# A change to a kernel

A Trainium2 kernel in raw Bass. Each change is traced through the code before it is run; then its result is given, and at the end why.

## The inputs

From the reference program:

~~~python
kernel_name = 'mk_adaln_d1_jaxref_r8_39fba8'
_drawn_inputs = setup_inputs
def setup_inputs(seed: int=0):
    np.random.seed(seed)
    _w = jnp.asarray
    def _L0_attn_setup():
        import jax, jax.numpy as jnp
        import numpy as np
        N_HEADS = 16
        def _alibi_causal_mask(T, n_heads, dtype):
            slopes = (1.0 / jnp.power(2.0, jnp.arange(1, n_heads + 1, dtype=dtype)))[:, None, None]
            idx = jnp.arange(T)
            rel = (idx[None, :] - idx[:, None]).astype(dtype)
            alibi = jnp.tril(rel)
            causal = jnp.where(idx[None, :] > idx[:, None], -jnp.inf, 0.0).astype(dtype)
            return (alibi + causal)[None, :, :] * slopes
        key = jax.random.key(seed)
        ks = jax.random.split(key, 5)
        B, T, C = (2, 256, 128)
        scale = 0.02
        return {'x': jax.random.normal(ks[0], (B, T, C), dtype=jnp.float32), 'W_attn': jax.random.normal(ks[1], (C, 3 * C), dtype=jnp.float32) * scale, 'b_attn': jax.random.normal(ks[2], (3 * C,), dtype=jnp.float32) * scale, 'W_proj': jax.random.normal(ks[3], (C, C), dtype=jnp.float32) * scale, 'b_proj': jax.random.normal(ks[4], (C,), dtype=jnp.float32) * scale}
    _L0_attn_in = _L0_attn_setup()
    def _L0_ffn_setup():
        import jax, jax.numpy as jnp
        import numpy as np
        B, S, D, F_DIM, E, TOPK = (2, 128, 128, 512, 8, 2)
        key = jax.random.key(seed)
        k0, k1, k2, k3 = jax.random.split(key, 4)
        hidden_states = jax.random.normal(k0, (B, S, D), dtype=jnp.float32)
        router_w = jax.random.normal(k1, (E, D), dtype=jnp.float32) * 0.02
        w1 = jax.random.normal(k2, (E, F_DIM, D), dtype=jnp.float32) * 0.02
        w2 = jax.random.normal(k3, (E, D, F_DIM), dtype=jnp.float32) * 0.02
        expert_scale = jnp.ones((E,), dtype=jnp.float32)
        return {'hidden_states': hidden_states, 'router_w': router_w, 'w1': w1, 'w2': w2, 'expert_scale': expert_scale}
    _L0_ffn_in = _L0_ffn_setup()
    _L0_c = _w((lambda *s: np.random.randn(*s).astype(np.float32) * 0.05)(1, 128))
    _L0_wmod = _w((lambda *s: np.random.randn(*s).astype(np.float32) * 0.05)(128, 6 * 128) * 128 ** (-0.5))
    _d = {'L0_attn_x': _L0_attn_in['x'], 'L0_attn_W_attn': _L0_attn_in['W_attn'], 'L0_attn_b_attn': _L0_attn_in['b_attn'], 'L0_attn_W_proj': _L0_attn_in['W_proj'], 'L0_attn_b_proj': _L0_attn_in['b_proj'], 'L0_ffn_router_w': _L0_ffn_in['router_w'], 'L0_ffn_w1': _L0_ffn_in['w1'], 'L0_ffn_w2': _L0_ffn_in['w2'], 'L0_ffn_expert_scale': _L0_ffn_in['expert_scale'], 'L0_c': _L0_c, 'L0_wmod': _L0_wmod}
    _x0 = _d['L0_attn_x']
    _d['L0_attn_x'] = jax.random.normal(jax.random.fold_in(jax.random.key(seed), 1), (1, 2048, 128), dtype=_x0.dtype)
    del _x0
    return _d
def setup_inputs(seed=0):
    import zlib
    import numpy as np
    out = dict(_drawn_inputs(seed))
    spreads = {'L0_ffn_expert_scale': (1.0, 0.6)}
    factors = {'L0_attn_W_attn': 8.0,
     'L0_attn_b_attn': 8.0,
     'L0_attn_W_proj': 8.0,
     'L0_attn_b_proj': 8.0,
     'L0_ffn_router_w': 7.208,
     'L0_ffn_w1': 6.346,
     'L0_ffn_w2': 6.311,
     'L0_c': 5.332,
     'L0_wmod': 5.65}
    for name, (base, spread) in spreads.items():
        noise = np.random.default_rng([zlib.crc32(name.encode()), seed]).standard_normal(out[name].shape)
        drawn = base * np.exp(spread * noise) if base else spread * noise
        out[name] = jnp.asarray(drawn.astype(out[name].dtype))
    for name, factor in factors.items():
        out[name] = (out[name] * factor).astype(out[name].dtype)
    return out
~~~

## The kernel

This version passes the check below. Parts that the changes do not touch are left out, as marked.

~~~python
from contextlib import ExitStack
import numpy as np
import concourse.bass as bass
from concourse import mybir
T, C, H, D = 2048, 128, 16, 8
P = 128
NT = T // P
CW = 512
NC_ = T // CW
TPC = CW // P
HG = 4
G = H // HG
E, F, TOPK = 8, 512, 2
FC = F // P
EPS = 1e-5
BIG = -1e30
PAIRS = HG // 2
HALF = P // 2
PRODUCTS = 6
ALIBI0 = PRODUCTS * D
MAX0 = ALIBI0 + 4
ROWS1, ROWS2 = MAX0, MAX0 + 3
STEPS = [(j, kbs) for j in range(NC_) for kbs in [[kb] for kb in range(TPC * j)] + [[TPC * j], [TPC * j + 1, TPC * j + 3], [TPC * j + 2]]]
NSTEP = len(STEPS)
START = [[s[0] for s in STEPS].index(j) for j in range(NC_)] + [NSTEP]
def task_rows(j, c):
    return [(r,) for r in range(TPC)] if c < j else [(0, 1), (2,), (3,)]
TASKS = [(j, c, rs, b) for j in range(NC_) for c in range(j + 1) for rs in task_rows(j, c) for b in range(PAIRS)]
NTASK = len(TASKS)
TSTART = [[t[0] for t in TASKS].index(j) for j in range(NC_)] + [NTASK]
SETTLE = 2
AHEAD = 7
LEAD = NTASK - TSTART[NC_ - 1] + SETTLE + AHEAD
RING1, RING2 = 4, 3
SLOTS = 2
def width(j, sb):
    return CW - P * max(0, sb - TPC * j)
def value_parts(j, kbs):
    parts, at_ = [], 0
    for kb in kbs:
        w = width(j, kb)
        for c in range(CW - w, CW, P):
            parts.append((kb, at_ + c - (CW - w), c, c + P))
        at_ += w
    halves = []
    for piece in (parts[:len(parts) // 2], parts[len(parts) // 2:]):
        joined = []
        for kb, a, c0, c1 in piece:
            if joined and joined[-1][0] == kb:
                joined[-1] = (kb, joined[-1][1], joined[-1][2], c1)
            else:
                joined.append((kb, a, c0, c1))
        halves.append(joined)
    return halves
VALUE_PARTS = [value_parts(j, kbs) for j, kbs in STEPS]
PASS2 = [HG * sum(width(j, kb) for kb in kbs) for j, kbs in STEPS]
def plan(first):
    if first:
        knots = [(PAIRS * START[j], TSTART[j + 1] + SETTLE + AHEAD) for j in range(NC_)] + [(PAIRS * NSTEP, NTASK + LEAD)]
        knots[1:1] = [(PAIRS, TSTART[2] + SETTLE)]
    else:
        knots = [(0, LEAD), (PAIRS * NSTEP, NTASK + LEAD)]
    rows_ = []
    for p in range(NSTEP):
        row = []
        for b in range(PAIRS):
            x = PAIRS * p + b + 1
            for (x0, y0), (x1, y1) in zip(knots, knots[1:]):
                if x0 <= x <= x1:
                    want = y0 + (y1 - y0) * (x - x0) // (x1 - x0)
            row.append(want)
        rows_.append(row)
    return rows_
PLAN = {first: plan(first) for first in (True, False)}
def turns(p, first, last):
    found = []
    for u in range(2 * NC_ if not last else NC_):
        end = TSTART[u % NC_ + 1] + NTASK * (u // NC_)
        if first and u == 0:
            at = -1
        elif end + SETTLE <= (0 if first else LEAD):
            continue
        else:
            steps = [q for q in range(NSTEP) if PLAN[first][q][-1] >= end + SETTLE]
            if not steps:
                continue
            at = steps[0]
        if at == p:
            found.append(u)
    return found
COPY_AT = {START[1]: 0, START[2]: 1, START[3]: 2, NSTEP: 3}
UNITS = [(g, j) for j in range(NC_) for g in range(G)]
NORM_AT = [17, 17, 18, 18, 19, 20, 21, 21, 23, 23, 24, 25, 27, 28, 29]
PROJECT = {22: 0, 26: 1, 30: 2}
RESIDUAL = {p + 1: c for p, c in PROJECT.items()}
TURN = {25: 0, 29: 1, 33: 2}
HIGH = {26: 0, 30: 1, 34: 2}
LOGITS = {27: 0, 31: 1, 35: 2}
ROUTE = {32: 0, 33: 1, 34: 2, 35: 3}
ROUTE_EXP = {33: 0, 34: 1}
W1_AT = [2, 4, 6, 8, 10, 12, 14, 16]
W2_AT = W1_AT
WEIGHTS_AT = NSTEP
LAST_WAY = {2: "project", 3: "turn", 4: "logits"}
def take(e, s, n):
    e.wait_ge(s, n)
    e.sem_inc(s, -n)
class Own:
    def __init__(self, e, s):
        self.e, self.s, self.n = e, s, 0
    def inc(self, ins):
        self.n += 1
        ins.then_inc(self.s, 1)
        return self.n
    def wait(self, n=None):
        self.e.wait_ge(self.s, self.n if n is None else n)
    def reset(self):
        self.wait()
        self.e.sem_inc(self.s, -self.n)
        self.n = 0
def build(nc, a):
    fp32, bf16, fp32r = mybir.dt.float32, mybir.dt.bfloat16, mybir.dt.float32r
    ALU, ACT, AX = mybir.AluOpType, mybir.ActivationFunctionType, mybir.AxisListType
    ds = bass.ds
    with ExitStack() as ctx:
        def sb(name, shape, dt=fp32):
            return ctx.enter_context(nc.sbuf_tensor(name, shape, dt))
        def under(name, shape, dt=fp32):
            with nc.sbuf_tensor(name, shape, dt) as t:
                return t
        def sem(name):
            return ctx.enter_context(nc.semaphore(name))
# ... lines 133 to 140 left out
        ccol = sb("ccol", [P, 1])
        probs = under("probs", [P, 2, HG, CW])
        hs_lo = sb("hs_lo", [P, 2, FC, CW], fp32r)
        early = probs[:, :, :, :].rearrange("p k h t -> p (k h t)")
# ... lines 145 to 168 left out
        v_all = xn
        v_cur = sb("v_cur", [P, NT, HG, 32])
        w1T = under("w1T_sb", [P, E * F])
        w1_lo = sb("w1_lo", [P, E * F], fp32r)
        w2T = under("w2T_sb", [P, E * FC, C])
        w2_lo = sb("w2_lo", [P, E * FC, C], fp32r)
        aug0 = under("aug0", [P, 2, PAIRS, T], bf16)
        w2_hi = sb("w2_hi", [P, E * FC, C], fp32r)
        aug1 = under("aug1", [P, 2, PAIRS, T], bf16)
        hs_hi = sb("hs_hi", [P, 2, FC, CW], fp32r)
        q_aug, k_aug = ([x[:, k, :, :] for x in (aug0, aug1)] for k in range(2))
        part = sb("part", [P, 2, TPC * HG, NC_])
        nmax = sb("nmax", [P, 2, TPC, HG])
        nres = sb("nres", [P, 2, TPC, HG])
# ... lines 183 to 193 left out
        yn = sb("yn", [P, G * T])
# ... lines 195 to 207 left out
        b1 = ctx.enter_context(nc.psum_tensor("b1", [P, RING1, CW], fp32))
        b2 = ctx.enter_context(nc.psum_tensor("b2", [P, RING2, CW], fp32))
        pv = ctx.enter_context(nc.psum_tensor("pv", [P, CW], fp32))
        q_dram = nc.dram_tensor("q_scratch", (P, PRODUCTS, T), bf16, kind="Internal").ap()
        comb_dram = nc.dram_tensor("comb_scratch", (NT, E, P), fp32, kind="Internal").ap()
        k_dram = nc.dram_tensor("k_scratch", (P, PRODUCTS, T), bf16, kind="Internal").ap()
# ... lines 214 to 225 left out
        aug_in, aug_free, const_in = sem("aug_in"), sem("aug_free"), [sem("const_in0"), sem("const_in1")]
        s1_ready, s1_free = sem("s1_ready"), sem("s1_free")
        nmax_s, nmp_s = sem("nmax_s"), sem("nmp_s")
        s2_ready, exp_done = sem("s2_ready"), sem("exp_done")
        rows_s, rows_in = sem("rows_s"), [sem("rows_in0"), sem("rows_in1")]
        pv_done, yT_s, yn_s = sem("pv_done"), sem("yT_s"), sem("yn_s")
# ... lines 232 to 246 left out
        block = ctx.enter_context(nc.Block())
        def load_stack(e, g, buf, c0, c1, done):
            t0, t1 = c0 * CW, c1 * CW
            for half in range(2):
                rows_ = slice(HALF * half, HALF * half + ALIBI0)
                for aug, dram in ((q_aug, q_dram), (k_aug, k_dram)):
                    src = dram.rearrange("(g b s d) p t -> g s (d p) b t", b=PAIRS, s=2, d=D)
                    e.dma_start(aug[buf][rows_, :, t0:t1], src[g, half, :, :, t0:t1]).then_inc(done, 16)
        def load_alibi(e, g, buf, done):
            for half in range(2):
                rows_ = slice(HALF * half + ALIBI0, HALF * half + MAX0)
                for k, aug in enumerate((q_aug, k_aug)):
                    src = a["alibi"][k].rearrange("r (g b s) t -> g s r b t", b=PAIRS, s=2)
                    e.dma_start(aug[buf][rows_, :, :], src[g, half]).then_inc(done, 16)
        def send_rows(e, u, buf, halves=(0, 1)):
            t0 = (u % NC_) * CW
            for half in halves:
                for b in range(PAIRS):
                    row, n = HALF * half + MAX0, 3 * (PAIRS * half + b)
                    e.dma_start(q_aug[buf][row:row + 3, b, t0:t0 + CW], rows[n:n + 3, u % 2, :]).then_inc(rows_in[u % 2], 16)
        def unit_y(n):
            g, j = UNITS[n]
            return yn[:, g * T + j * CW:g * T + j * CW + CW]
        def shared(u, first):
            return first and u < NC_
        @block.sync
        def _(sp):
# ... lines 274 to 283 left out
            def constant_rows(k):
                load_alibi(sp, k, k, const_in[k])
                for half in range(2):
                    sp.dma_start(k_aug[k][HALF * half + MAX0:HALF * half + ROWS2, :, :], a["ones3"][:, 0:PAIRS, :]).then_inc(const_in[k], 16)
            constant_rows(0)
            for c in range(NC_ + 1):
# ... lines 290 to 299 left out
                if c:
                    sp.wait_ge(piece_out[c - 1], 6 * 16)
                    load_stack(sp, 0, 0, c - 1, c, aug0_in[c - 1])
            def group(g, first, last):
                for p in range(-1, NSTEP):
                    if first and p == 0:
                        constant_rows(1)
                        for dst, src in ((rwT[:, :], a["rwT"]), (tri8[:, :, :], a["tri8"]), (scale_bc[:, :], a["scale"].to_broadcast([P, E]))):
                            sp.dma_start(dst, src).then_inc(late_in, 16)
                    if p == (START[1] if first else 0) and not last:
                        take(sp, aug_free, 1)
                        load_stack(sp, g + 1, (g + 1) % 2, 0, NC_, aug_in)
                        if not first:
                            load_alibi(sp, g + 1, (g + 1) % 2, aug_in)
                    for u in turns(p, first, last):
                        take(sp, rows_s, 1)
                        send_rows(sp, u, (g + u // NC_) % 2, (0,) if shared(u, first) else (0, 1))
# ... lines 317 to 322 left out
            def store_weights(k):
                sp.wait_ge(ct_s, k + 1)
                n = slice(2 * TPC * k, 2 * TPC * (k + 1))
                sp.dma_start(comb_dram[n, :, :].rearrange("n e p -> (n e) p"), combT[:, :]).then_inc(ct_out, 16)
                sp.wait_ge(ct_out, 16 * (k + 1))
            def load_weights(c, first):
                for e in range(E):
                    if not first:
                        take(sp, cb_used, 1)
                    src = comb_dram[ds(c * TPC, TPC), e, :].unsqueeze(0).to_broadcast([P, TPC, P])
                    sp.dma_start(combB[e].rearrange("p (n t) -> p n t", n=TPC), src).then_inc(cb_in[e], 16)
            def store_output(c):
                take(sp, out_s, 1)
                sp.dma_start(o_v[:, ds(c * TPC, TPC), :], x_sb[:, ds(c * TPC, TPC), :]).then_inc(stored, 16)
            store_weights(0)
            load_weights(0, True)
            load_weights(1, False)
            store_output(0)
            store_weights(1)
            with sp.Fori(2, NC_) as c:
                load_weights(c, False)
                store_output(c - 1)
            store_output(NC_ - 1)
            sp.wait_ge(stored, 16 * NC_)
        @block.tensor
        def _(pe):
            mm = nc.tensor.matmul
            pe.wait_ge(wmod_in, 16)
            pe.wait_ge(silu_c, 1)
            for n, m in enumerate((0, 1, 3, 4)):
                last = mm(b1[:, 3, n:n + 1], wmod[:, m * C:(m + 1) * C], sil[:, :], start=True, stop=True)
            last.then_inc(mod_ps, 1)
            pe.wait_ge(w_in, 4 * 16)
            def turn_tokens(c, out, done):
                for i in range(TPC):
                    last = nc.tensor.transpose(out[:, i * P:(i + 1) * P], xn[:, TPC * c + i, :], ident[:, :])
                last.then_inc(done, 1)
            def turn_early(c):
                pe.wait_ge(xn_s, c + 1)
                if c >= 2:
                    pe.wait_ge(hT_s, c - 1)
                turn_tokens(c, b2[:, c % 2, :], xT_ps)
            turn_early(0)
            for c in range(NC_):
# ... lines 367 to 379 left out
                if c == 0:
                    pe.wait_ge(silbc_s, 1)
                    pe.wait_ge(modc_s, 1)
                    for n, m in enumerate((2, 5)):
                        last = mm(b1[:, 3, n * C:(n + 1) * C], silbc[:, :], wmod[:, m * C:(m + 1) * C], start=True, stop=True)
                    last.then_inc(gate_ps, 1)
# ... lines 386 to 388 left out
            def banks(c):
                return (b1[:, 0, :], b1[:, 1, :], b1[:, 2, :]) if c < NC_ - 1 else (pv[:, :], b2[:, 2, :], pv[:, :])
            def project(c, i):
                if i == 0:
# ... lines 393 to 397 left out
                for g in range(G):
                    last = mm(banks(c)[0][:, i * C:(i + 1) * C], yn[:, g * T + t:g * T + t + P], wproj[:, g, :], start=(g == 0), stop=(g == G - 1))
                if i == TPC - 1:
                    last.then_inc(pj_ps, 1)
            def turn_late(c):
                pe.wait_ge(xn_s, NC_ + c + 1)
                if 0 < c < NC_ - 1:
                    pe.wait_ge(hT_s, NC_ + c)
                turn_tokens(c, banks(c)[1], xT_ps)
            def logits(c):
                pe.wait_ge(hT_s, NC_ + c + 1)
                pe.wait_ge(late_in, 5 * 16)
                if 0 < c < NC_ - 1:
                    pe.wait_ge(lraw_s, c)
                for i in range(TPC):
                    t = (TPC * c + i) * P
                    last = mm(banks(c)[2][:, i * E:(i + 1) * E], hT[:, t:t + P], rwT[:, :], start=True, stop=True)
                last.then_inc(lg_ps, 1)
            def turn_weights(k):
                pe.wait_ge(comb_s, k + 1)
                out = b1[:, 3, :] if k == 0 else pv[:, :]
                nc.tensor.transpose(out[0:2 * TPC * E, 0:P], comb[:, 2 * TPC * k:2 * TPC * (k + 1), :], ident[:, :]).then_inc(ct_ps, 1)
            def group(g, first, last):
                n_task = [0]
                at = [0 if first else LEAD]
                freed = []
                n_exp = [0]
                def mask_out(pair, at_, table, cols):
                    for h, (c0, c1) in enumerate(cols):
                        for half in range(2):
                            k = slice(HALF * half, HALF * half + HALF)
                            ins = mm(pair[half][:, at_ + c0:at_ + c1], identh[k, h, :], table[k, h, c0:c1], start=False, stop=True, skip_group_check=True)
                    return ins
                def pass1(upto):
                    while at[0] < upto:
                        k = at[0]
                        j, c, rs, b = TASKS[k % NTASK]
                        buf = (g + k // NTASK) % 2
                        if first and k < NTASK and k == TSTART[j]:
                            pe.wait_ge(aug0_in[j], 4 * 16)
                        if first and k == 0:
                            pe.wait_ge(const_in[0], 6 * 16)
                        if k == NTASK:
                            take(pe, aug_in, (4 if first else 8) * 16)
                            if first:
                                pe.wait_ge(const_in[1], 6 * 16)
                        n_task[0] += 1
                        pe.wait_ge(s1_free, n_task[0])
                        pair = [b1[:, 2 * (k % SLOTS) + half, :] for half in range(2)]
                        at_ = 0
                        for r in rs:
                            w = (r + 1) * P if c == j else CW
                            for half in range(2):
                                n = slice(HALF * half, HALF * half + ROWS1)
                                t = j * CW + r * P
                                ins = mm(pair[half][:, at_:at_ + w], q_aug[buf][n, b, t:t + P], k_aug[buf][n, b, c * CW:c * CW + w], start=True, stop=True)
                            if c == j:
                                ins = mask_out(pair, at_ + r * P, maskQ, ((0, P), (HALF, P)))
                            at_ += w
                        ins.then_inc(s1_ready, 1)
                        at[0] += 1
                def turn(u):
                    take(pe, nmp_s, 1)
                    slot = len(freed) % RING2
                    wait_slot(0)
                    out = b2[0:3 * HG, slot, 0:CW // 2].bitcast(bf16)
                    for i in range(TPC):
                        last_ = nc.tensor.transpose(out[:, i * P:(i + 1) * P], nmp[:, u % 2, i, :, :], identb[:, :])
                    last_.then_inc(s2_ready, 1)
                    freed.append(None)
                def wait_slot(ahead):
                    k = len(freed) + ahead - RING2
                    if k >= 0:
                        if freed[k] is None:
                            k += 1
                        pe.wait_ge(*freed[k])
                def value_part(kb, hh, at_, c0, c1, step_):
                    j = STEPS[step_][0]
                    return mm(pv[32 * hh:32 * hh + 32, c0:c1], v_cur[:, kb, hh, :], probs[:, step_ % 2, hh, at_:at_ + c1 - c0],
                              start=(kb == 0 and c0 == 0), stop=(step_ + 1 == START[j + 1]), skip_group_check=True)
                def value_products(p, b):
                    j, kbs = STEPS[p - 1]
                    if b == 0:
                        pe.wait_ge(exp_done, HG * p)
                        if kbs[0] == 0 and (g or j):
                            pe.wait_ge(yT_s, NC_ * g + j)
                        if kbs[0] == TPC * j:
                            take(pe, v_ready, 1)
                    for n, (kb, at_, c0, c1) in enumerate(VALUE_PARTS[p - 1][b]):
                        for hh in range(HG):
                            ins = value_part(kb, hh, at_, c0, c1, p - 1)
                            if b == 0 and n == 0 and hh == 0 and (p - 1 == 0 or (p - 1 - START[3] in (4, 8, 12))):
                                ins.then_inc(v_used, 1)
                    if b == PAIRS - 1:
                        ins.then_inc(pv_done, 1)
                def scores(p, b):
                    j, kbs = STEPS[p]
                    for half in range(2):
                        wait_slot(half)
                    pair = [b2[:, (len(freed) + half) % RING2, :] for half in range(2)]
                    at_ = 0
                    for kb in kbs:
                        w = width(j, kb)
                        done = []
                        for half in range(2):
                            n = slice(HALF * half, HALF * half + ROWS2)
                            done.append(mm(pair[half][:, at_:at_ + w], k_aug[g % 2][n, b, kb * P:kb * P + P], q_aug[g % 2][n, b, (j + 1) * CW - w:(j + 1) * CW],
                                           start=True, stop=True))
                        if kb >= TPC * j:
                            done = [mask_out(pair, at_, maskT, ((0, HALF), (0, P)))]
                        at_ += w
                    done[-1].then_inc(s2_ready, 2)
                    for half in range(2):
                        n_exp[0] += 1
                        freed.append((exp_done, n_exp[0]))
                def step(p):
                    if p == 0:
                        for u in turns(-1, first, last):
                            pass1(TSTART[u + 1] + SETTLE)
                            turn(u)
                            pass1(TSTART[u + 1] + SETTLE + AHEAD)
                    if p < NSTEP:
                        j, kbs = STEPS[p]
                        for b in range(PAIRS):
                            if p == START[j] and b == 0:
                                take(pe, rows_in[j % 2], HG * 16)
                            scores(p, b)
                            pass1(min(PLAN[first][p][b], NTASK) if last else PLAN[first][p][b])
                            if p >= 1 and p - 1 not in START[first:NC_]:
                                value_products(p, b)
                            elif p >= 1 and b == PAIRS - 1:
                                for half in range(PAIRS):
                                    value_products(p, half)
                            if last and p in PROJECT:
                                if p == min(PROJECT) and b == 0:
                                    assert at[0] == NTASK
                                    pe.wait_ge(s1_free, n_task[0] + SLOTS)
                                for half in range(2):
                                    project(PROJECT[p], 2 * b + half)
                        for u in turns(p, first, last):
                            turn(u)
                    if last:
                        for way, do in ((TURN, turn_late), (LOGITS, logits)):
                            if p in way:
                                do(way[p])
                        if p == WEIGHTS_AT:
                            turn_weights(0)
                    if p == NSTEP:
                        for b in range(PAIRS):
                            value_products(p, b)
                for p in range(NSTEP + 1):
                    step(p)
                pe.sem_inc(s1_free, -n_task[0])
                pe.sem_inc(exp_done, -n_exp[0])
            pe.sem_inc(aug_free, 1)
            group(0, True, False)
            pe.sem_inc(aug_free, 1)
            group(1, False, False)
            pe.sem_inc(aug_free, 1)
            group(2, False, False)
            group(3, False, True)
            pe.wait_ge(late_in, 5 * 16)
            pe.wait_ge(w1_s, E)
            pe.wait_ge(hlo_s, NC_ - 1)
            pe.wait_ge(lraw_s, NC_ - 1)
            pe.sem_inc(lo_s, RING1)
            pe.sem_inc(y_free, 2)
            def turn_back():
                take(pe, acc_s, 1)
                for i in range(TPC):
                    last = nc.tensor.transpose(b2[:, 2, i * P:(i + 1) * P], acc[:, i * P:(i + 1) * P], ident[:, :])
                last.then_inc(back_s, 1)
            def chunk(t0, number):
                def down(e):
                    pe.wait_ge(lo_s, RING1 + FC * (e + 1))
                    pe.wait_ge(y_free, e + 1)
                    if number == 0:
                        pe.wait_ge(w2_pool, e + 1)
                    for f in range(FC):
                        n = e * FC + f
                        for k, (w, h) in enumerate(((w2_hi, hs_hi), (w2_hi, hs_lo), (w2_lo, hs_hi))):
                            last = mm(b2[:, e % 2, :], w[:, n, :], h[:, e % 2, f, :], start=(f == 0 and k == 0), stop=(f == FC - 1 and k == 2))
                    last.then_inc(y_ready, 1)
                for e in range(E):
                    if number == 0 and e in LAST_WAY:
                        {"project": lambda c: [project(c, i) for i in range(TPC)], "turn": turn_late, "logits": logits}[LAST_WAY[e]](NC_ - 1)
                    for f in range(FC):
                        n = e * FC + f
                        pe.wait_ge(lo_s, n + 1)
                        if number == 0 and n == RING1 - 1:
                            pe.wait_ge(ct_s, 1)
                        hi, lo = w1_hi[:, n * P:(n + 1) * P], w1_lo[:, n * P:(n + 1) * P]
                        mm(b1[:, n % RING1, :], hi, h_hi[:, ds(t0, CW)], start=True, stop=False)
                        mm(b1[:, n % RING1, :], hi, h_lo[:, ds(t0, CW)], start=False, stop=False)
                        mm(b1[:, n % RING1, :], lo, h_hi[:, ds(t0, CW)], start=False, stop=True).then_inc(up_ready, 1)
                    if e:
                        down(e - 1)
                    elif number != 0:
                        turn_back()
                down(E - 1)
                pe.sem_inc(lo_s, -E * FC)
                pe.sem_inc(y_free, -E)
            chunk(0, 0)
            pe.wait_ge(hlo_s, NC_)
# ... lines 602 to 607 left out
        def _(dve):
            own = Own(dve, dve_s)
            own.inc(nc.vector.memset(ones[:, :], 1.0))
            def statistics(c, setup=False):
                if setup:
                    dve.wait_ge(x_in[c], 16)
# ... lines 614 to 620 left out
            def scale_tokens(c):
                dve.wait_ge(rstd_s, NC_ + c + 1)
                for n in range(TPC * c, TPC * (c + 1)):
                    last = nc.vector.tensor_scalar(xn[:, n, :], x_sb[:, n, :], mv[:, n, 0:1], rstd[:, n:n + 1], ALU.subtract, ALU.mult)
                last.then_inc(xn_s, 1)
# ... lines 626 to 636 left out
            def biased_values(c):
                dve.wait_ge(v_ps, c + 1)
                nc.vector.tensor_tensor(v_all[:, TPC * c:TPC * (c + 1), :], b1[:, 2, :].rearrange("p (b c) -> p b c", b=TPC),
                                        bv_bc[:, None, :].to_broadcast([P, TPC, C]), ALU.add).then_inc(v_s, 1)
# ... lines 641 to 667 left out
            def norm(n):
                g, j = UNITS[n]
                dve.wait_ge(yT_s, NC_ * g + j + 1)
                if n >= 4:
                    dve.wait_ge(yn_s, n - 3)
# ... lines 673 to 678 left out
            mine = Own(dve, dve_g)
            def group(first, last):
                n_task, at = 0, 0 if first else LEAD
                for p in range(-1, NSTEP + 1):
                    upto = PLAN[first][p][-1] if 0 <= p < NSTEP else 0
                    if last:
                        upto = min(upto, NTASK)
                        for way, do in ((RESIDUAL, residual), (LOGITS, keep_logits), (ROUTE, lambda part_: route(0, part_))):
                            if p in way:
                                do(way[p])
                        for n in range(len(NORM_AT)):
                            if p == NORM_AT[n]:
                                norm(n)
                        if p == WEIGHTS_AT:
                            keep_weights(0)
                    while at < upto:
                        k = at % NTASK
                        j, c, rs, b = TASKS[k]
                        n_task += 1
                        dve.wait_ge(s1_ready, n_task)
                        slot, at_ = 2 * (k % SLOTS), 0
                        for r in rs:
                            w = (r + 1) * P if c == j else CW
                            dst = part[:, j % 2, :, c].rearrange("p (r s b) -> p r s b", s=2, b=PAIRS)[:, r, :, b]
                            ins = nc.vector.tensor_reduce(dst, b1[:, slot:slot + 2, at_:at_ + w], AX.X, ALU.max)
                            at_ += w
                        ins.then_inc(s1_free, 1)
                        at += 1
                        if k + 1 == TSTART[j + 1]:
                            mine.inc(nc.vector.memset(tick[:, 0:1], 0.0))
                            mine.wait()
                            nc.vector.tensor_reduce(nmax[:, j % 2, :, :].rearrange("p r h -> p (r h)"), part[:, j % 2, :, 0:j + 1], AX.X, ALU.max,
                                                    negate=True).then_inc(nmax_s, 1)
                dve.sem_inc(s1_ready, -n_task)
                mine.reset()
            V = nc.vector
            def step(ins):
                own.inc(ins)
                own.wait()
            def residual(c):
                dve.wait_ge(pj_ps, c + 1)
                xc = x_sb[:, TPC * c:TPC * (c + 1), :]
                o = (pv[:, :] if c == NC_ - 1 else b1[:, 0, :]).rearrange("p (b c) -> p b c", b=TPC)
                V.tensor_tensor(xc, o, xc, ALU.add).then_inc(x2_s, 1)
                dve.wait_ge(x2_s, c + 1)
                statistics(c)
                scale_tokens(c)
            def keep_logits(c):
                dve.wait_ge(lg_ps, c + 1)
                o = (pv if c == NC_ - 1 else b1[:, 2, :])[:, 0:TPC * E].rearrange("p (n e) -> p n e", e=E)
                V.tensor_copy(lraw[:, TPC * c:TPC * (c + 1), :], o).then_inc(lraw_s, 1)
                if c < NC_ - 1:
                    dve.wait_ge(hhi_s, c + 1)
                t = slice(CW * c, CW * (c + 1))
                V.tensor_tensor(h_lo[:, t], hT[:, t], h_hi[:, t].bitcast(fp32), ALU.subtract).then_inc(hlo_s, 1)
# ... lines 734 to 770 left out
            def keep_weights(k):
                dve.wait_ge(ct_ps, k + 1)
                V.tensor_copy(combT[:, :], (b1[:, 3, :] if k == 0 else pv[:, :])[0:2 * TPC * E, 0:P]).then_inc(ct_s, 1)
            dve.wait_ge(mask_in, 7 * 16)
            group(True, False)
# ... lines 776 to 789 left out
            def chunk(t_last, number):
                def add(e):
                    take(dve, cb_in[e], 16)
                    dve.wait_ge(y_ready, e + 1)
                    V.tensor_tensor(acc[:, :] if e == 0 else tmp, b2[:, e % 2, :], combB[e], ALU.mult).then_inc(y_free, 1)
                    mine.inc(V.memset(tick[:, 0:1], 0.0))
                    mine.wait()
                    if e == 0:
                        V.memset(tick[:, 3:4], 0.0).then_inc(cb_used, 1)
                    else:
                        V.tensor_tensor(acc[:, :], acc[:, :], tmp, ALU.add).then_inc(cb_used, 1)
                        mine.inc(V.memset(tick[:, 1:2], 0.0))
                        mine.wait()
                for e in range(E):
                    for f in range(FC):
                        n = e * FC + f
                        dve.wait_ge(hs_ready, n + 1)
                        V.tensor_tensor(hs_lo[:, e % 2, f, :], probs[:, e % 2, f, :], hs_hi[:, e % 2, f, :].bitcast(fp32), ALU.subtract).then_inc(lo_s, 1)
                    if e:
                        add(e - 1)
                    elif number != 0:
                        finish(t_last)
                    if number == 0:
                        if e == 1:
                            residual(NC_ - 1)
                        if e == 3:
                            keep_logits(NC_ - 1)
                            route(1, 0)
                        if e == 5:
                            route(1, 1)
                    if number == 1 and e in (2, 6):
                        route(1, 2 + (e == 6))
                add(E - 1)
                V.memset(tick[:, 4:5], 0.0).then_inc(acc_s, 1)
                dve.sem_inc(y_ready, -E)
                dve.sem_inc(hs_ready, -E * FC)
                mine.reset()
            chunk(None, 0)
# ... lines 828 to 833 left out
        def _(act):
            for dst, src, done in ((ccol[:, :], a["ccol"], c_in), (wmod[:, :], a["wmod"], wmod_in)):
                act.dma_start(dst, src).then_inc(done, 16)
            act.wait_ge(c_in, 16)
            nc.scalar.activation(sil[:, :], ccol[:, :], ACT.Silu).then_inc(silu_c, 1)
            own = Own(act, act_s)
            def features(c, k):
                act.wait_ge(xT_ps, NC_ * k + c + 1)
                turned_ = b2[:, c % 2, :] if k == 0 else b1[:, 1, :] if c < NC_ - 1 else b2[:, 2, :]
                for dst in (hT, h_hi)[:1 if k == 0 or c < NC_ - 1 else 2]:
                    last = nc.scalar.activation(dst[:, c * CW:(c + 1) * CW], turned_, ACT.Identity,
                                                bias=modc[:, 2 * k:2 * k + 1], scale=modc[:, 2 * k + 1:2 * k + 2])
                last.then_inc(hT_s, 1)
            def scale_tokens(c):
                act.wait_ge(rstd_s, c + 1)
                for n in range(TPC * c, TPC * (c + 1)):
                    last = nc.scalar.activation(xn[:, n, :], x_sb[:, n, :], ACT.Identity, bias=nmr[:, n:n + 1], scale=rstd[:, n:n + 1])
                last.then_inc(xn_s, 1)
            scale_tokens(0)
            act.wait_ge(modc_s, 1)
            act.wait_ge(bqk_s, 1)
            features(0, 0)
            scale_tokens(1)
            for c in range(NC_):
                for n in range(2):
                    act.wait_ge(qk_ps, 2 * c + n + 1)
                    if c:
                        act.wait_ge(piece_s, 2 * (c - 1) + n + 1)
                    if c >= 2 and n == 0:
                        act.wait_ge(piece_out[c - 2], 6 * 16)
                    for dst in (q32[:, n, :], pieces[:, c % 2, n, 0, :]):
                        last = nc.scalar.activation(dst, b1[:, n, :], ACT.Identity, bias=bqk[:, n:n + 1], scale=D ** -0.5 if n == 0 else 1.0)
                    last.then_inc(q32_s, 1)
                if c + 1 < NC_:
                    features(c + 1, 0)
                for n in range(2):
                    act.wait_ge(res_s, 2 * c + n + 1)
                    nc.scalar.activation(pieces[:, c % 2, n, 1, :], res[:, n, :], ACT.Copy).then_inc(piece2_s, 1)
                if c + 2 < NC_:
                    scale_tokens(c + 2)
            def route_exp(k, b):
                n = slice(2 * TPC * k, 2 * TPC * (k + 1))
                if b == 0:
                    act.wait_ge(lg_s, k + 1)
                    nc.scalar.activation(pr[:, n, :], lg[:, n, :], ACT.Exp).then_inc(pe_s, 1)
                else:
                    act.wait_ge(d_s, k + 1)
                    nc.scalar.activation(wtop[:, 1, n], wtop[:, 0, n], ACT.Exp).then_inc(ed_s, 1)
            def group(g, first, last):
                n2 = 0
                def turned(u, n2):
                    act.wait_ge(s2_ready, n2)
                    copy = nc.scalar.activation(rows[:, u % 2, :], b2[0:3 * HG, (n2 - 1) % RING2, 0:CW // 2].bitcast(bf16), ACT.Copy)
                    if shared(u, first):
                        own.inc(copy)
                        own.wait()
                        act.sem_inc(rows_s, 1)
                        send_rows(act, u, 0, (1,))
                    else:
                        copy.then_inc(rows_s, 1)
                for u in turns(-1, first, last):
                    n2 += 1
                    turned(u, n2)
                for p in range(NSTEP + 1):
                    if p < NSTEP:
                        w = PASS2[p] // HG
                        if p >= 2:
                            act.wait_ge(pv_done, p - 1)
                        for hh in range(HG):
                            n2 += 1
                            act.wait_ge(s2_ready, n2)
                            nc.scalar.activation(probs[:, p % 2, hh, 0:w], b2[:, (n2 - 1) % RING2, 0:w], ACT.Exp).then_inc(exp_done, 1)
                        for u in turns(p, first, last):
                            n2 += 1
                            turned(u, n2)
                    if last and p in TURN:
                        features(TURN[p], 1)
                    if last and p in ROUTE_EXP:
                        route_exp(0, ROUTE_EXP[p])
                    if p in COPY_AT:
                        j = COPY_AT[p]
                        act.wait_ge(pv_done, p)
                        nc.scalar.activation(yn[:, g * T + j * CW:g * T + j * CW + CW], pv[:, :], ACT.Copy).then_inc(yT_s, 1)
                act.sem_inc(s2_ready, -n2)
                act.sem_inc(pv_done, -NSTEP)
            group(0, True, False)
            group(1, False, False)
            group(2, False, False)
            group(3, False, True)
            def chunk(number):
                for n in range(E * FC):
                    e, f = divmod(n, FC)
                    if number == 0 and f == 0 and LAST_WAY.get(e) == "turn":
                        features(NC_ - 1, 1)
                    act.wait_ge(up_ready, n + 1)
                    for dst in (probs, hs_hi):
                        last = nc.scalar.activation(dst[:, e % 2, f, :], b1[:, n % RING1, :], ACT.Silu)
                    last.then_inc(hs_ready, 1)
                    if number in (0, 1) and n == 5 * FC - 1:
                        route_exp(1, number)
                act.sem_inc(up_ready, -E * FC)
            chunk(0)
            chunk(1)
            with act.Fori(2, NC_):
                chunk(None)
        @block.gpsimd
        def _(pool):
            own = Own(pool, pool_s)
            norms = [0]
            def deviation(c, setup=False):
                norms[0] += 1
                pool.wait_ge(var_s, norms[0])
# ... lines 946 to 948 left out
                if setup:
# ... lines 950 to 953 left out
                    nc.gpsimd.tensor_scalar(nmr[:, n], nmr[:, n], -1.0, None, ALU.mult).then_inc(rstd_s, 1)
                else:
                    nc.gpsimd.tensor_tensor(rstd[:, n], rstd[:, n], neg_half[:, 0:TPC], ALU.pow).then_inc(rstd_s, 1)
            own.inc(nc.gpsimd.memset(neg_half[:, :], -0.5))
# ... lines 958 to 974 left out
            def values(q, g):
                b = slice(TPC * q, TPC * (q + 1))
                src = v_all[:, b, ds(g * HG * D, HG * D)].rearrange("p b (h d) -> p b h d", d=D)
                nc.gpsimd.tensor_copy(v_cur[:, b, :, 0:D], src).then_inc(v_ready, 1)
            for q in range(3):
# ... lines 980 to 991 left out
            def normal(n):
                take(pool, rT_s, 1)
                nc.gpsimd.tensor_tensor(unit_y(n), unit_y(n), yB[n % 4].rearrange("p b q -> p (b q)"), ALU.mult).then_inc(yn_s, 1)
            def group(g, first, last):
                for p in range(-1, NSTEP + 1):
                    for u in turns(p, first, last):
                        cut_maxima(u)
                    if p == 1:
                        take(pool, v_used, 1)
                        values(3, g)
                    if last and p in RESIDUAL:
                        deviation(RESIDUAL[p])
                    for n in range(len(NORM_AT) if last else 0):
                        if p == NORM_AT[n]:
                            normal(n)
                    for q in range(3):
                        if p == START[3] + TPC * (q + 1) + 1:
                            take(pool, v_used, 1)
                            if not last:
                                values(q, g + 1)
                    if last and p in HIGH:
                        c = HIGH[p]
                        pool.wait_ge(hT_s, NC_ + c + 1)
                        t = slice(CW * c, CW * (c + 1))
                        nc.gpsimd.tensor_copy(h_hi[:, t], hT[:, t]).then_inc(hhi_s, 1)
                    if g == G - 2 and p in W1_AT:
                        e = W1_AT.index(p)
                        if e == 0:
                            pool.wait_ge(late_in, 5 * 16)
                        w = slice(e * F, (e + 1) * F)
                        own.inc(nc.gpsimd.tensor_copy(w1_hi[:, w], w1T[:, w]))
                        own.wait()
                        nc.gpsimd.tensor_tensor(w1_lo[:, w], w1T[:, w], w1_hi[:, w].bitcast(fp32), ALU.subtract).then_inc(w1_s, 1)
                    if last and p in W2_AT:
                        e = W2_AT.index(p)
                        n = slice(e * FC, (e + 1) * FC)
                        own.inc(nc.gpsimd.tensor_copy(w2_hi[:, n, :], w2T[:, n, :]))
                        own.wait()
                        nc.gpsimd.tensor_tensor(w2_lo[:, n, :], w2T[:, n, :], w2_hi[:, n, :].bitcast(fp32), ALU.subtract).then_inc(w2_pool, 1)
                mine.reset()
# ... lines 1032 to 1037 left out
def kernel(L0_attn_x, L0_attn_W_attn, L0_attn_b_attn, L0_attn_W_proj, L0_attn_b_proj, L0_ffn_router_w, L0_ffn_w1, L0_ffn_w2,
# ... lines 1039 to 1076 left out
    aps = {n: nc.dram_tensor(f"in_{n}", v.shape, mybir.dt.from_np(v.dtype), kind="ExternalInput").ap() for n, v in arrays.items()}
    aps["out"] = nc.dram_tensor("out_0", (T, C), mybir.dt.float32, kind="ExternalOutput").ap()
# ... lines 1079 to 1082 left out
~~~

## The check

Each version is built for the chip and then run in the instruction-level simulator with its race detector on. The run must end, and the outputs must be finite and agree with the reference within bounds. A version can fail by a data race, a semaphore race, a deadlock, NaN or inf, wrong values, a read of memory that it has not written, or a refusal by the build. The simulator fills memory that was never written with NaN and refuses most reads of bytes that still belong to an earlier tile.

## Change 1, to the kernel above

~~~diff
--- before.py
+++ after.py
@@ -28,9 +28,8 @@
 TASKS = [(j, c, rs, b) for j in range(NC_) for c in range(j + 1) for rs in task_rows(j, c) for b in range(PAIRS)]
 NTASK = len(TASKS)
 TSTART = [[t[0] for t in TASKS].index(j) for j in range(NC_)] + [NTASK]
-SETTLE = 2
-AHEAD = 7
-LEAD = NTASK - TSTART[NC_ - 1] + SETTLE + AHEAD
+SETTLE, AHEAD = 4, 4
+SETTLE0, AHEAD0 = 2, 7
 RING1, RING2 = 4, 3
 SLOTS = 2
 def width(j, sb):
@@ -54,17 +53,19 @@
     return halves
 VALUE_PARTS = [value_parts(j, kbs) for j, kbs in STEPS]
 PASS2 = [HG * sum(width(j, kb) for kb in kbs) for j, kbs in STEPS]
+PASSED = [sum(PASS2[:p]) for p in range(NSTEP + 1)]
+LEAD = max(TSTART[j + 1] + SETTLE + AHEAD - NTASK * PASSED[START[j]] // PASSED[NSTEP] for j in range(NC_))
 def plan(first):
     if first:
-        knots = [(PAIRS * START[j], TSTART[j + 1] + SETTLE + AHEAD) for j in range(NC_)] + [(PAIRS * NSTEP, NTASK + LEAD)]
-        knots[1:1] = [(PAIRS, TSTART[2] + SETTLE)]
+        knots = [(PASSED[START[j]], TSTART[j + 1] + SETTLE0 + AHEAD0) for j in range(NC_)] + [(PASSED[NSTEP], NTASK + LEAD)]
+        knots[1:1] = [(PASSED[1], TSTART[2] + SETTLE0)]
     else:
-        knots = [(0, LEAD), (PAIRS * NSTEP, NTASK + LEAD)]
+        knots = [(0, LEAD), (PASSED[NSTEP], NTASK + LEAD)]
     rows_ = []
     for p in range(NSTEP):
         row = []
         for b in range(PAIRS):
-            x = PAIRS * p + b + 1
+            x = PASSED[p] + PASS2[p] * (b + 1) // PAIRS
             for (x0, y0), (x1, y1) in zip(knots, knots[1:]):
                 if x0 <= x <= x1:
                     want = y0 + (y1 - y0) * (x - x0) // (x1 - x0)
@@ -75,20 +76,19 @@
 def turns(p, first, last):
     found = []
     for u in range(2 * NC_ if not last else NC_):
-        end = TSTART[u % NC_ + 1] + NTASK * (u // NC_)
+        settled = TSTART[u % NC_ + 1] + NTASK * (u // NC_) + (SETTLE0 if first and u < NC_ else SETTLE)
         if first and u == 0:
             at = -1
-        elif end + SETTLE <= (0 if first else LEAD):
+        elif settled <= (0 if first else LEAD):
             continue
         else:
-            steps = [q for q in range(NSTEP) if PLAN[first][q][-1] >= end + SETTLE]
+            steps = [q for q in range(NSTEP) if PLAN[first][q][-1] >= settled]
             if not steps:
                 continue
             at = steps[0]
         if at == p:
             found.append(u)
     return found
-COPY_AT = {START[1]: 0, START[2]: 1, START[3]: 2, NSTEP: 3}
 UNITS = [(g, j) for j in range(NC_) for g in range(G)]
 NORM_AT = [17, 17, 18, 18, 19, 20, 21, 21, 23, 23, 24, 25, 27, 28, 29]
 PROJECT = {22: 0, 26: 1, 30: 2}
@@ -417,11 +417,11 @@
                 pe.wait_ge(comb_s, k + 1)
                 out = b1[:, 3, :] if k == 0 else pv[:, :]
                 nc.tensor.transpose(out[0:2 * TPC * E, 0:P], comb[:, 2 * TPC * k:2 * TPC * (k + 1), :], ident[:, :]).then_inc(ct_ps, 1)
+            freed = []
+            n_exp = [0]
             def group(g, first, last):
                 n_task = [0]
                 at = [0 if first else LEAD]
-                freed = []
-                n_exp = [0]
                 def mask_out(pair, at_, table, cols):
                     for h, (c0, c1) in enumerate(cols):
                         for half in range(2):
@@ -476,17 +476,18 @@
                     return mm(pv[32 * hh:32 * hh + 32, c0:c1], v_cur[:, kb, hh, :], probs[:, step_ % 2, hh, at_:at_ + c1 - c0],
                               start=(kb == 0 and c0 == 0), stop=(step_ + 1 == START[j + 1]), skip_group_check=True)
                 def value_products(p, b):
-                    j, kbs = STEPS[p - 1]
+                    g_, q = (g, p - 1) if p else (g - 1, NSTEP - 1)
+                    j, kbs = STEPS[q]
                     if b == 0:
-                        pe.wait_ge(exp_done, HG * p)
-                        if kbs[0] == 0 and (g or j):
-                            pe.wait_ge(yT_s, NC_ * g + j)
+                        pe.wait_ge(exp_done, HG * (NSTEP * g_ + q + 1))
+                        if kbs[0] == 0 and (g_ or j):
+                            pe.wait_ge(yT_s, NC_ * g_ + j)
                         if kbs[0] == TPC * j:
                             take(pe, v_ready, 1)
-                    for n, (kb, at_, c0, c1) in enumerate(VALUE_PARTS[p - 1][b]):
+                    for n, (kb, at_, c0, c1) in enumerate(VALUE_PARTS[q][b]):
                         for hh in range(HG):
-                            ins = value_part(kb, hh, at_, c0, c1, p - 1)
-                            if b == 0 and n == 0 and hh == 0 and (p - 1 == 0 or (p - 1 - START[3] in (4, 8, 12))):
+                            ins = value_part(kb, hh, at_, c0, c1, q)
+                            if b == 0 and n == 0 and hh == 0 and (q == 0 or (q - START[3] in (4, 8, 12))):
                                 ins.then_inc(v_used, 1)
                     if b == PAIRS - 1:
                         ins.then_inc(pv_done, 1)
@@ -513,9 +514,9 @@
                 def step(p):
                     if p == 0:
                         for u in turns(-1, first, last):
-                            pass1(TSTART[u + 1] + SETTLE)
+                            pass1(TSTART[u + 1] + SETTLE0)
                             turn(u)
-                            pass1(TSTART[u + 1] + SETTLE + AHEAD)
+                            pass1(TSTART[u + 1] + SETTLE0 + AHEAD0)
                     if p < NSTEP:
                         j, kbs = STEPS[p]
                         for b in range(PAIRS):
@@ -523,9 +524,9 @@
                                 take(pe, rows_in[j % 2], HG * 16)
                             scores(p, b)
                             pass1(min(PLAN[first][p][b], NTASK) if last else PLAN[first][p][b])
-                            if p >= 1 and p - 1 not in START[first:NC_]:
+                            if p not in START:
                                 value_products(p, b)
-                            elif p >= 1 and b == PAIRS - 1:
+                            elif (p or g) and b == 0:
                                 for half in range(PAIRS):
                                     value_products(p, half)
                             if last and p in PROJECT:
@@ -542,13 +543,12 @@
                                 do(way[p])
                         if p == WEIGHTS_AT:
                             turn_weights(0)
-                    if p == NSTEP:
+                    if last and p == NSTEP:
                         for b in range(PAIRS):
                             value_products(p, b)
                 for p in range(NSTEP + 1):
                     step(p)
                 pe.sem_inc(s1_free, -n_task[0])
-                pe.sem_inc(exp_done, -n_exp[0])
             pe.sem_inc(aug_free, 1)
             group(0, True, False)
             pe.sem_inc(aug_free, 1)
@@ -879,8 +879,10 @@
                 else:
                     act.wait_ge(d_s, k + 1)
                     nc.scalar.activation(wtop[:, 1, n], wtop[:, 0, n], ACT.Exp).then_inc(ed_s, 1)
-            def group(g, first, last):
-                n2 = 0
+            def copy_values(g, j):
+                act.wait_ge(pv_done, NSTEP * g + START[j + 1])
+                nc.scalar.activation(yn[:, g * T + j * CW:g * T + j * CW + CW], pv[:, :], ACT.Copy).then_inc(yT_s, 1)
+            def group(g, first, last, n2):
                 def turned(u, n2):
                     act.wait_ge(s2_ready, n2)
                     copy = nc.scalar.activation(rows[:, u % 2, :], b2[0:3 * HG, (n2 - 1) % RING2, 0:CW // 2].bitcast(bf16), ACT.Copy)
@@ -897,9 +899,11 @@
                 for p in range(NSTEP + 1):
                     if p < NSTEP:
                         w = PASS2[p] // HG
-                        if p >= 2:
-                            act.wait_ge(pv_done, p - 1)
+                        if NSTEP * g + p >= 2:
+                            act.wait_ge(pv_done, NSTEP * g + p - 1)
                         for hh in range(HG):
+                            if p in START and (p or g) and hh == HG // 2:
+                                copy_values(*((g, START.index(p) - 1) if p else (g - 1, NC_ - 1)))
                             n2 += 1
                             act.wait_ge(s2_ready, n2)
                             nc.scalar.activation(probs[:, p % 2, hh, 0:w], b2[:, (n2 - 1) % RING2, 0:w], ACT.Exp).then_inc(exp_done, 1)
@@ -910,16 +914,13 @@
                         features(TURN[p], 1)
                     if last and p in ROUTE_EXP:
                         route_exp(0, ROUTE_EXP[p])
-                    if p in COPY_AT:
-                        j = COPY_AT[p]
-                        act.wait_ge(pv_done, p)
-                        nc.scalar.activation(yn[:, g * T + j * CW:g * T + j * CW + CW], pv[:, :], ACT.Copy).then_inc(yT_s, 1)
-                act.sem_inc(s2_ready, -n2)
-                act.sem_inc(pv_done, -NSTEP)
-            group(0, True, False)
-            group(1, False, False)
-            group(2, False, False)
-            group(3, False, True)
+                if last:
+                    copy_values(g, NC_ - 1)
+                return n2
+            n2 = group(0, True, False, 0)
+            n2 = group(1, False, False, n2)
+            n2 = group(2, False, False, n2)
+            group(3, False, True, n2)
             def chunk(number):
                 for n in range(E * FC):
                     e, f = divmod(n, FC)
~~~

### Trace

1. The hunks, in order.
 - Constants: `SETTLE, AHEAD = 4, 4`, with `SETTLE0, AHEAD0 = 2, 7` for group 0.
 - `PASSED`, `LEAD`, `plan`: the first-pass schedule is now spaced by exponential work.
 - `turns`: the threshold uses SETTLE0 or SETTLE. `COPY_AT` goes away.
 - PE: `freed` and `n_exp` span all groups. This affects the b2 ring slots and `exp_done`.
 - `value_products`: global counts, and a group's last step moves into the next group. It touches pv, probs, `v_ready`, `v_used`, `pv_done` and `yT_s`.
 - `step`: chunk-start steps run both value halves at b == 0; the tail at NSTEP remains only for `last`. The `exp_done` reset is removed.
 - ACT: `copy_values` between exponentials 1 and 2 of a chunk-start step; global `n2` and `pv_done`; resets removed.

2. Tables. Steps per chunk are 4j+3, so `START` = [0, 3, 10, 21, 36]. `TSTART` = [0, 6, 20, 42, 72] and NTASK = 72. `PASSED` at the starts is 0, 5120, 18432, 39936, 69632. The LEAD candidates are 14-0, 28-5, 50-19 and 80-41, giving 14, 23, 31, 39. LEAD = 39 and a group ends at 111.

3. Could two turns share a step, so that `freed[k + 1]` is None too?
 - Group 0 thresholds are 22, 44, 74, 82, 96. The plan meets 22 at p=0, 44 before p=10, 74 at p=18, 82 at p=21 and 96 at p=28. Thresholds 118 and 148 exceed 111.
 - Groups 1 and 2: 46 at p=3, 76 at p=18, 82 at p=21, 96 at p=28. Group 3 has only the first two.
 - All are distinct. Rows for chunks 2 and 3 precede steps 10 and 21, and the next group's chunks 0 and 1 come from u=4 and u=5. Each take of `rows_in[j % 2]` precedes the next send of that parity: in groups 1 and 2, u=2 at p=3 follows the take at p=0, and u=4 at p=21 follows the take at p=10. This closes.

4. Do slot numbers agree across groups? PE uses `len(freed) % RING2`, adding one entry per turn and two per `scores`; `s2_ready` gets 1 and 2. ACT reads `(n2 - 1) % RING2` with `n2` returned and passed on. Neither is reset. They agree.

5. Could the mid-step copy deadlock? At p=3, PE runs `scores(3,0)`, then value steps for q=2 in both halves, then `scores(3,1)`. ACT does exponentials 0 and 1, then waits `pv_done >= 3`. The value step needs `exp_done >= 12`, all from steps 0 to 2. `scores(3,1)` waits for the last exponential of step 2 and the first of step 3, or the latter alone after a turn; both are ahead of the copy. No cycle. At p=0, g=1, the copy waits for 36, supplied by value step q=35, which needs `exp_done >= 144`. That also closes.

6. pv and probs. The next chunk's first value matmul waits `yT_s >= NC_ * g_ + j`: before q=3 of group 0 it waits 1, so it cannot collide with ACT's read. Probs half 35 % 2 = 1 stays live into the next group. Step 0 writes half 0 after `pv_done >= 36g - 1`; step 1 writes half 1 after 36g. The last group ends with `copy_values` waiting for 144. Closed.

7. v_cur. `values(3,g)` needs `v_used` from q=0 of the new group. PE matmuls complete in program order, so the deferred kb=14 reads are finished by then. `values(0..2,g+1)` use q=25, 29, 33 as before. Closed.

8. Last group. At p=22, b=0, x = 43008 and the plan gives 39+44 = 83, clipped to 72, so the assertion `at[0] == NTASK` holds. The norms at 18, 21 and 25 for g=3 need copies at steps 3, 10 and 21. Closed.

9. Which waits left with the removed tail? The old code, before leaving a group, ran `value_products(NSTEP, b)`, starting with `pe.wait_ge(exp_done, HG * p)` at 144. That meant every exponential of step 35, and so every `scores(35, *)` matmul, was complete. Directly afterwards comes `pe.sem_inc(aug_free, 1)`. Does anything replace that wait?
 - Group 0, p=35, b=1: `scores(35,1)` reads `k_aug[0]` at block 14 and `q_aug[0]` at the columns of chunk 3, b=1.
 - Then `pass1(111)`. The plan at b=0 is 110, so one task follows. Its `s1_free` wait concerns earlier slot users, with SLOTS = 2; those tasks were issued before `scores(35,1)`.
 - `value_products(35,1)` has no wait, since the wait is under `b == 0`. No turn falls at p=35. At p=36 a non-last group does nothing.
 - Then `pe.sem_inc(s1_free, -n_task[0])` and `pe.sem_inc(aug_free, 1)`.

10. Is the standalone increment ordered after those matmuls? The Trainium skill (PSUM, engine vs sequencer instructions) says a sequencer instruction waits only until earlier instructions are dispatched, not completed, and that such an increment is no completion signal. `scores(35,0)` is covered, because `scores(35,1)` waits for an exponential that consumed it. `scores(35,1)` is not.

11. What does the increment release? In SP's `group(1, False, False)`, p=0: `take(sp, aug_free, 1)`, then `load_stack(sp, 2, 0, 0, NC_, aug_in)`, which writes all T columns of rows 0:48 and 64:112 of `q_aug[0]` and `k_aug[0]`, plus the ALiBi rows. Those are the bytes `scores(35,1)` of group 0 reads.
 - Another order on SP? Its last `take(sp, rows_s, 1)` of group 0 is for u=5 at p=28. SP has no printed wait tied to step 35.
 - The same occurs at the change from group 1 to 2, with buffer 1.
 - The kernel's ACT code handles a comparable case by `own.inc(copy)`, `own.wait()`, then `act.sem_inc(rows_s, 1)`: the copy's own completion is awaited before the bare increment. PE has no such wait here.

12. Does the `s1_free` decrement become unsafe too? PE has waited for at least n_task, so the value stays nonnegative, and late DVE increments simply add. Closed. The interior of `cut_maxima` is left out, but the turns that bound it are distinct and in order.

13. Weighing. The schedule, ring and value pipeline close. What remains is a read-then-overwrite with no ordering edge: `scores(35,1)` against the stack load released by `aug_free`. In time the DMA's start-up probably hides it, so values would likely be right and no hang arises; a race detector following completion edges should report it. The doubt is whether the detector counts PE's bare increment as ordered behind PE's matmuls. The forecast is a data race on the aug buffers at the first group change.

Verdict before the run: it fails with a data race (chance of passing: 30 in 100).

### Result

The version failed with a data race.

~~~text
RaceCondition: Single-core race (core 0)
WRITE(aug0) without proper synchronization with prior op READ(aug0) which is PE instruction #1097, but this WRITE is only synchronized with PE instructions through #1080. The current op is SDMA packets on HWDGE queue of SP (qSPDynamicHW) engines 0,1,2,3,4,5,6,7,8,9,10,11,12,13,14,15 (#90 on engine 0).
Prior Instruction I-1830 :  PE Matmult wait:S[exp_done]>=141 out=[dt.float32@b2_set+512:[[1536, 128], [1, 256]]] in=[dt.bfloat16@aug0_set+3840:[[8192, 55], [1, 256]], dt.bfloat16@aug0_set+7936:[[8192, 55], [1, 128]]] start_tensor_calc=True stop_tensor_calc=True tile_size=(64, 128) tile_position=(0, 0) 
Current Instruction I-166 :  SP DMACopy out=[dt.bfloat16@aug0_set:[[8192, 48], [2048, 2], [1, 2048]]] in=[dt.bfloat16@q_scratch_set+786432:[[2048, 48], [196608, 2], [1, 2048]]] queue=qSPDynamicHW mode=Copy oob_is_err=True cce_op=AluOpType.bypass single_packet=False ant_dge_precooked=True  update:S[aug_in]+=16
~~~

## Trying a fix

Steps 9 to 11 found it. Read #1097 is the group 0 matmul of `scores(35, 1)`; the writer, DMA #90, is `load_stack` released by `aug_free`, ordered only through #1080. The release can follow `exp_done >= 144`, and `>= 288` for buffer 1; the deferred `value_products` already waits for both.

~~~diff
--- before.py
+++ after.py
@@ -481,4 +481,6 @@
                     if b == 0:
                         pe.wait_ge(exp_done, HG * (NSTEP * g_ + q + 1))
+                        if p == 0 and not last:
+                            pe.sem_inc(aug_free, 1)
                         if kbs[0] == 0 and (g_ or j):
                             pe.wait_ge(yT_s, NC_ * g_ + j)
@@ -552,7 +554,5 @@
             pe.sem_inc(aug_free, 1)
             group(0, True, False)
-            pe.sem_inc(aug_free, 1)
             group(1, False, False)
-            pe.sem_inc(aug_free, 1)
             group(2, False, False)
             group(3, False, True)
~~~

The last exponential of step 35 waits for `s2_ready` from the end of `scores(35, 1)`, so the moved release follows every read of the old buffer. Three releases still meet three takes. Work before the release needs nothing from the new load, so no cycle appears. The remaining risk is a second race hidden behind this one, perhaps in the left-out `cut_maxima`, where the changed spacing of the first pass matters. Chance of passing: 77 in 100.

The patched version passed the check.

The run confirms that the moved release leaves no race, semaphore race or deadlock that the check finds, at both group changes; the patched version was not run on a chip. The patch cures the fault: it adds no wait and places the increment behind one that PE already makes. The release now follows the next group's `scores(0, 0)` and the `pass1` call after it. The printed lines show no other place to mend.

## Why change 1 failed

The Trainium skill (PSUM) gives the deciding rule: a sequencer instruction waits for the dispatch, not the completion, of earlier engine instructions. Before the change, the wait for 144 in the group-end `value_products` protected the bare `pe.sem_inc(aug_free, 1)`. By the same rule a chip has no ordering either and can be harmed. Whether the overwrite would reach the bytes before the read ends was not tested on a chip.

The trace in hindsight. Steps 9 to 11 decided it. The recount agrees on `START`, `TSTART`, `PASSED`, LEAD 39, the turn steps, x = 43008 giving 83, and the plan value 110 at step 35. The result settles step 13's doubt: the detector does not order a bare PE increment behind PE's matmuls. The matching race on buffer 1 at the next change was not shown on its own; the patch moves that increment behind the wait for 288 too. Step 11 relied on printed SP lines, with some of that block left out; the message bears it out.

To carry over. When work moves past a bare semaphore increment on any engine, check whether the moved code held the completion wait that made the increment safe, and which of that engine's reads or writes may still be in flight when the buffer is released.
